# A change to a kernel

A Trainium2 kernel in raw Bass. Each change is traced through the code before it is run; then its result is given, and at the end why.

## The inputs

From the reference program:

~~~python
kernel_name = 'mk_conv_seq_d4_conv_nchw512_r2_819ffb'
~~~

The reference program's inputs, by name, type and shape:

~~~text
x: float32 [64, 256, 14, 14]
L0_conv_bn1_g: float32 [256]
L0_conv_bn1_b: float32 [256]
L0_conv_bn1_m: float32 [256]
L0_conv_bn1_v: float32 [256]
L0_conv_w_qkv_dw: float32 [256, 1, 3, 3]
L0_conv_w_qkv_pw: float32 [768, 256]
L0_conv_rel_table: float32 [169, 4]
L0_conv_w_out_dw: float32 [256, 1, 3, 3]
L0_conv_w_out_pw: float32 [256, 256]
L0_conv_bn2_g: float32 [256]
L0_conv_bn2_b: float32 [256]
L0_conv_bn2_m: float32 [256]
L0_conv_bn2_v: float32 [256]
L0_conv_w_mlp: float32 [256, 256]
L1_conv_gn_w: float32 [256]
L1_conv_gn_b: float32 [256]
L1_conv_qkv_w: float32 [768, 256]
L1_conv_qkv_b: float32 [768]
L1_conv_proj_w: float32 [256, 256]
L1_conv_proj_b: float32 [256]
L2_conv_norm_w: float32 [256]
L2_conv_norm_b: float32 [256]
L2_conv_qkv_w: float32 [768, 256]
L2_conv_qkv_b: float32 [768]
L2_conv_proj_w: float32 [256, 256]
L2_conv_proj_b: float32 [256]
L3_conv_gamma: float32 [256]
L3_conv_beta: float32 [256]
L3_conv_wq: float32 [256, 256]
L3_conv_bq: float32 [256]
L3_conv_wk: float32 [256, 256]
L3_conv_bk: float32 [256]
L3_conv_wv: float32 [256, 256]
L3_conv_bv: float32 [256]
L3_conv_wo: float32 [256, 256]
L3_conv_bo: float32 [256]
~~~

## The kernel

This version passes the check below. Parts that the changes do not touch are left out, as marked.

~~~python
import numpy as np
import concourse.bass as bass
from concourse import mybir
from contextlib import ExitStack
F32 = mybir.dt.float32
F32R = mybir.dt.float32r
I32 = mybir.dt.int32
ACT = mybir.ActivationFunctionType
ALU = mybir.AluOpType
AX = mybir.AxisListType
IMAGES, CH, SIDE = 64, 256, 14
TOK = SIDE * SIDE
HALF = TOK // 2
PAIRS = IMAGES // 2
KC = CH // 128
N2 = 2 * TOK
PAD = SIDE + 2
EPS = 1e-5
R7 = 7
T7 = R7 * R7
H0, D0 = 4, CH // 4
SCALE0 = D0 ** -0.5
H2, D2 = 8, CH // 8
SCALE2 = D2 ** -0.5
SCALE3 = CH ** -0.5
MAGIC = float(0x5F3759DF)
NEWTON = 3
SLOTS = 16
LOAD_X = -8
BN1 = (0, 1)
CONV1 = (1, 2, 4, 4, 5, 5, 6, 6, 6)
RESIZE = (7, 9)
# ... lines 33 to 36 left out
LOAD_RES = 23
# ... lines 38 to 42 left out
HOP = 62
L2_QK = ((53, 54), (57, 58))
L2_V = (55, 60)
ATT = 55
UNITS = 2 * H2
COUPLES = UNITS // 2
L2_RDEN, L2_RT, L2_REP, L2_PROJ = ATT + UNITS, 71, (72, 73), (73, 74)
GN3 = (76, 77, 77, 79)
HOP_OUT = 77
L3_V, L3_Q, L3_S, L3_T, L3_O = (81, 82, 83, 84), (85, 86), (87, 88), (89, 90), (91, 92)
STORE = 91
LAST_LAG = STORE // SLOTS
W_SHAPES = {
# ... lines 56 to 61 left out
    "v1": (128, KC, CH), "vb1_rep": (128, KC, HALF), "p1": (128, KC, CH), "pb1": (128, KC),
    "gn2_w": (128, 4), "gn2_b": (128, 4), "q2": (128, KC, CH), "k2": (128, KC, CH), "v2": (128, KC, CH),
    "qb2": (128, KC), "kb2": (128, KC), "vb2": (128, KC), "p2": (128, KC, CH), "pb2": (128, KC),
    "heads": (H2, KC, 128), "eye": (128, 128),
    "gn3_w": (128, 4), "gn3_b": (128, 4), "q3": (128, KC, CH), "k3": (128, KC, CH), "v3": (128, KC, CH),
    "o3": (128, KC, CH), "qb3": (128, KC), "kb3": (128, KC), "vb3": (128, KC), "ob3": (128, KC),
    "qb3_rep": (128, KC, HALF),
}
W_PARTS = {"kvb1": CH}
W_EARLY = ("k1", "q1", "v1", "vb1_rep", "p1", "q2", "k2", "v2", "vb2", "q3", "k3", "v3", "o3", "vb3", "qb3_rep")
SPLIT = {"kv1": 2 * CH, "q1": CH, "q2": CH, "k2": CH, "v2": CH, "v3": CH + 2, "q3": CH}
def build(nc, a):
    ctx = ExitStack()
    with ctx:
        def sb(name, shape, dt=F32):
            return ctx.enter_context(nc.sbuf_tensor(name, shape, dt))
        def sem(name):
            return ctx.enter_context(nc.semaphore(name))
        class Count:
            def __init__(self, name, per):
                self.sem, self.per = sem(name), per
            def at(self, p, k):
                return p * self.per + k
        class Bank:
            def __init__(self, name, tensor, uses):
                self.t = tensor
                self.before, fills, reads = {}, 0, 0
                self.first = uses[0][0]
                for use, f, r in uses:
                    self.before[use] = (fills, reads, f, r)
                    fills, reads = fills + f, reads + r
                self.filled, self.emptied = Count(name + "_filled", fills), Count(name + "_emptied", reads)
            def full(self, p, use):
                fills, _, f, _ = self.before[use]
                return self.filled.at(p, fills + f)
            def free(self, p, use):
                return self.emptied.at(p, self.before[use][1])
            def read(self, p, use):
                _, reads, _, r = self.before[use]
                return self.emptied.at(p, reads + r)
        def psum(name):
            return ctx.enter_context(nc.psum_tensor(name, [128, 512], F32))
# ... lines 104 to 106 left out
                w[name] = sb("w_" + name, list(shape))
        ws = {name: sb(f"ws_{name}", [128, 2, KC, columns], F32R) for name, columns in SPLIT.items()}
        bn_scale, bn_shift = sb("bn_scale", [128, 4]), sb("bn_shift", [128, 4])
        bn_v, bn_half = sb("bn_v", [128, 4]), sb("bn_half", [128, 4])
        bn_y, bn_t = sb("bn_y", [128, 4]), sb("bn_t", [128, 4])
        kvb1 = w["kvb1"]
        qb2s = sb("qb2s", [128, KC])
        pb2 = sb("pb2", [128, KC])
        qu3 = sb("qu3", [128, KC])
        ob3 = sb("ob3", [128, KC])
        bqk3 = sb("bqk3", [HALF, 1])
        x_in = sb("x_in", [128, KC, N2])
        with ExitStack() as early:
            for name in W_EARLY:
                w[name] = early.enter_context(nc.sbuf_tensor("w_" + name, list(W_SHAPES[name]), F32))
        x_res = sb("x_res", [128, KC, N2])
        xpad = sb("xpad", [128, KC, 2 * PAD, PAD])
        CR = 2 * PAD - 2
        y1 = sb("y1", [128, KC, 2 * PAD, SIDE])
        rs_d = sb("rs_d", [128, 2 * SIDE, 6])
        rs_x = sb("rs_x", [128, 2 * SIDE, R7])
        rs_e = sb("rs_e", [128, 2, 6, R7])
        yr = sb("yr", [128, KC, 2, 2, 64])
        q0 = sb("q0", [128, 2, N2])
        k0 = sb("k0", [128, 2, 2, T7])
        v0 = sb("v0", [128, 2, 2, 128])
        s0 = sb("s0", [HALF, 2, 8, T7])
        m0 = sb("m0", [HALF, 2, 8])
        d0 = sb("d0", [HALF, 2, 8])
        r0 = sb("r0", [HALF, 2, 8])
        p0 = sb("p0", [HALF, 8, 2, 64])
        pt0 = sb("pt0", [128, 2, 2, TOK])
        opad = sb("opad", [128, 2, 2 * PAD, PAD])
        y2 = sb("y2", [128, KC, 2 * PAD, SIDE])
        act0 = sb("act0", [128, KC, N2])
        x1 = sb("x1", [128, KC, N2])
        xn1 = sb("xn1", [128, KC, N2])
        xs1 = sb("xs1", [128, 2, KC, N2], F32R)
        kv = sb("kv", [HALF, 4, 2 * CH])
        nmk = sb("nmk", [HALF, 4])
        sk = sb("sk", [HALF, 4])
        rk = sb("rk", [HALF, 4])
        nmq = sb("nmq", [128, KC, 2])
        bq_less = sb("bq_less", [128, KC, 2])
        qe = sb("qe", [128, KC, N2])
# ... lines 152 to 202 left out
        def uses(*names, reads=1):
            return [(name, 1, reads) for name in names]
        ps_b = psum("ps_b")
        bank_a = Bank("l0_attention", psum("ps_a"), [
            *uses("q0", "q1", "k"), *uses("v", reads=2), *uses("s0", "s1", "t0", "t1"), *uses("o0", "o1", reads=2)])
        bank_b = Bank("l0_tail", ps_b, uses("pw0", "pw1", "mlp0", "mlp1"))
        bank_n = Bank("l2_tail", ps_b, uses("rt", "rep0", "rep1", "proj0", "proj1"))
        bank_c = Bank("l1_main", psum("ps_c"), [
            *uses("gn", "kv0", "kv1", "kv2", "kv3"), *uses("q0", "q1", "ctx0", "ctx1", reads=2), *uses("out0", "out1")])
        bank_d = Bank("l2_head", psum("ps_d"), uses("gn", "q0", "k0", "v0", "q1", "k1", "v1"))
        bank_e = Bank("l3_main", psum("ps_e"), [
            *uses("gn", "v0", "v1", "v2", "v3", "q0", "q1"), *uses("s0", "s1", reads=2), *uses("t0", "t1"),
            *uses("o0", "o1", reads=2)])
        in_turn = [use for j in range(COUPLES) for use in ((("s", j), 1, 2), (("t", j), 1, 1))]
        bank_s = (Bank("l2_even_heads", psum("ps_s"), in_turn), Bank("l2_odd_heads", psum("ps_t"), in_turn))
        bank_o = Bank("l2_heads_out", psum("ps_o"), [(0, H2 // 2, 1), (1, H2 // 2, 1)])
        weights_in = sem("weights_in")
        consts_set = sem("consts_set")
        sp_held, pool_held, dve_held = sem("sp_held"), sem("pool_held"), sem("dve_held")
        bn_steps = sem("bn_steps")
        fold_filled = sem("fold_filled")
        early_high, early_steps = sem("early_high"), sem("early_steps")
        x_loaded = Count("x_loaded", 16)
        res_loaded = Count("res_loaded", 16)
        bn1_done = Count("bn1_done", KC)
        conv1_steps = Count("conv1_steps", KC * 9)
        resize_steps = Count("resize_steps", KC * 9)
# ... lines 230 to 250 left out
        def run(eng, step):
            for t in range(-1, LAST_LAG + 1):
                step(t)
            with eng.Fori(LAST_LAG + 1, PAIRS - 1) as t:
                step(t)
            for t in range(PAIRS - 1, PAIRS + LAST_LAG):
                step(t)
        def pair_of(t, u, start):
            if start % SLOTS != u:
                return None
            p = t - start // SLOTS
            return p if not isinstance(t, int) or 0 <= p < PAIRS else None
        def linker(eng, count, p, k):
            done = [k]
            def link(ins):
                done[0] += 1
                ins.then_inc(count.sem, 1)
                eng.wait_ge(count.sem, count.at(p, done[0]))
            return link
        def has_before(p):
            return not isinstance(p, int) or p > 0
        def of_image(i):
            return slice(i * TOK, (i + 1) * TOK)
        def of_tile(i, tc):
            return slice(i * TOK + tc * HALF, i * TOK + (tc + 1) * HALF)
        def of_chunk(m):
            return slice(128 * m, 128 * (m + 1))
        def conv_images(tile, c):
            return tile[:, c].rearrange("p (i r) n -> p i r n", i=2)[:, :, 0:SIDE, :]
        def inside(tile, c):
            return tile[:, c].rearrange("p (i r) n -> p i r n", i=2)[:, :, 1:SIDE + 1, 1:SIDE + 1]
        def window(tile, c, k):
            return tile[:, c, k // 3:k // 3 + CR, k % 3:k % 3 + SIDE]
        def turned(n):
            return pt2[:, n % 2].rearrange("p c n -> p (c n)")
        def of_fold(k):
            return slice(k * CH, (k + 1) * CH)
        def early_sources():
            def parts(name, k, src, at=0):
                columns = slice(at, at + src.shape[-1])
                return ws[name][:, 0, k, columns], ws[name][:, 1, k, columns], src
            for k in range(KC):
                yield parts("kv1", k, w["k1"][:, k])
                for name in ("q1", "q2", "k2", "v2"):
                    yield parts(name, k, w[name][:, k])
            for k in range(KC):
                yield parts("kv1", k, bank_a.t[:, of_fold(k)], CH)
                yield parts("q3", k, bank_c.t[:, of_fold(k)])
                yield parts("v3", k, (bank_d, bank_e)[k].t[:, 0:CH + 2])
        WEIGHTS = 16 * len(W_SHAPES)
        CONSTS = 5
        BN_STEPS = 3 + 3 * NEWTON + 3 + 1
        FOLDS = 6
        PLAIN = KC * 5
        FOLDED = KC * 3
        EARLY_STEPS = PLAIN + FOLDED + 5
        @block.sync
        def _(sp):
            for name in W_SHAPES:
                dst = w[name][:]
                if name in W_PARTS:
                    dst = dst[..., 0:W_PARTS[name]]
                sp.dma_start(dst, a[name]).then_inc(weights_in, 16)
            sp.wait_ge(weights_in, WEIGHTS)
            def alone():
                sp.sem_inc(sp_held, 1)
            def step(t):
                for u in range(SLOTS):
                    p = pair_of(t, u, LOAD_X)
                    if p is not None:
                        sp.wait_ge(bn1_done.sem, bn1_done.at(p, 0))
                        alone()
                        sp.dma_start(x_in[:].rearrange("p c n -> p (c n)"),
                                     a["x"][bass.ds(p, 1)].rearrange("o p n -> (o p) n")).then_inc(x_loaded.sem, 16)
                    p = pair_of(t, u, LOAD_RES)
                    if p is not None:
                        sp.wait_ge(bank_b.emptied.sem, bank_b.free(p, "pw0"))
                        alone()
                        sp.dma_start(x_res[:].rearrange("p c n -> p (c n)"),
                                     a["x"][bass.ds(p, 1)].rearrange("o p n -> (o p) n")).then_inc(res_loaded.sem, 16)
                    p = pair_of(t, u, HOP)
                    if p is not None:
                        sp.wait_ge(bank_c.emptied.sem, bank_c.read(p, "out1"))
                        alone()
                        if has_before(p):
                            sp.wait_ge(bank_n.emptied.sem, bank_n.read(p - 1, "proj1"))
                            alone()
                        sp.dma_start(x2b[:], x2[:]).then_inc(hop_done.sem, 16)
                    p = pair_of(t, u, HOP_OUT)
                    if p is not None:
                        sp.wait_ge(bank_n.emptied.sem, bank_n.read(p, "proj1"))
                        alone()
                        sp.wait_ge(stored.sem, stored.at(p, 0))
                        alone()
                        sp.dma_start(out[:], x3[:]).then_inc(out_ready.sem, 16)
                    p = pair_of(t, u, STORE)
                    if p is not None:
                        sp.wait_ge(bank_e.emptied.sem, bank_e.read(p, "o1"))
                        alone()
                        sp.dma_start(a["out"][bass.ds(p, 1)].rearrange("o p n -> (o p) n"),
                                     out[:].rearrange("p c n -> p (c n)")).then_inc(stored.sem, 16)
            run(sp, step)
            sp.wait_ge(stored.sem, stored.at(PAIRS, 0))
        @block.gpsimd
        def _(pool):
            g = nc.gpsimd
            pool.wait_ge(early_steps, EARLY_STEPS)
            for tile in (xpad, opad, yr, p0, v0):
                g.memset(tile[:], 0.0).then_inc(consts_set, 1)
            pool.wait_ge(consts_set, CONSTS)
            def alone():
                pool.sem_inc(pool_held, 1)
            def resize(p, c):
                link = linker(pool, resize_steps, p, 9 * c)
                pool.wait_ge(conv1_steps.sem, conv1_steps.at(p, KC * 8 + c + 1))
                y = conv_images(y1, c)
                d = rs_d[:].rearrange("p (i r) n -> p i r n", i=2)
                x = rs_x[:].rearrange("p (i r) n -> p i r n", i=2)
                frac_x = w["frac"][:].unsqueeze(1).broadcast_to([128, 2 * SIDE, 6])
                frac_y = w["frac"][:].unsqueeze(1).unsqueeze(3).broadcast_to([128, 2, 6, R7])
                link(g.tensor_tensor(d, y[:, :, :, 1:12:2], y[:, :, :, 0:11:2], ALU.subtract))
                link(g.tensor_tensor(rs_d[:], rs_d[:], frac_x, ALU.mult))
                link(g.tensor_tensor(x[:, :, :, 0:6], y[:, :, :, 0:11:2], d, ALU.add))
                alone()
                link(g.tensor_copy(x[:, :, :, 6], y[:, :, :, 13]))
                link(g.tensor_tensor(rs_e[:], x[:, :, 1:12:2, :], x[:, :, 0:11:2, :], ALU.subtract))
                link(g.tensor_tensor(rs_e[:], rs_e[:], frac_y, ALU.mult))
                if has_before(p):
                    pool.wait_ge(bank_a.emptied.sem, bank_a.read(p - 1, "v"))
                first = yr[:, c, :, 0, 0:T7].rearrange("p i (a b) -> p i a b", a=R7)
                link(g.tensor_tensor(first[:, :, 0:6, :], x[:, :, 0:11:2, :], rs_e[:], ALU.add))
                alone()
                link(g.tensor_copy(first[:, :, 6, :], x[:, :, 13, :]))
                alone()
                link(g.tensor_copy(yr[:, c, :, 1, 0:T7], yr[:, c, :, 0, 0:T7]))
            def normalized(p, n, bank, src, dst):
                t = gn[n]
                weight, bias = w[f"gn{n}_w"], w[f"gn{n}_b"]
                link = linker(pool, t.steps, p, 0)
                pool.wait_ge(bank.emptied.sem, bank.read(p, "gn"))
                pool.wait_ge(t.done.sem, t.done.at(p, 0))
                link(g.tensor_tensor(t.t[:], t.group[:, 0], t.group[:, 0], ALU.mult))
                link(g.tensor_tensor(t.v[:], t.group[:, 1], t.t[:], ALU.subtract))
# ... lines 394 to 407 left out
                link(g.tensor_tensor(t.shift[:], bias[:], t.t[:], ALU.subtract))
                for c in range(KC):
                    for i in range(2):
                        j = 2 * c + i
                        alone()
                        g.tensor_scalar(dst[:, c, of_image(i)], src[:, c, of_image(i)], t.scale[:, j:j + 1],
                                        t.shift[:, j:j + 1], ALU.mult, ALU.add).then_inc(t.done.sem, 1)
            def step(t):
                for u in range(SLOTS):
                    for i in range(2):
                        p = pair_of(t, u, L0_SUM[i])
                        if p is not None:
                            pool.wait_ge(l0_soft_steps.sem, l0_soft_steps.at(p, 4 * (i + 1)))
                            pool.wait_ge(bank_a.emptied.sem, bank_a.free(p, "q0"))
                            g.tensor_tensor(p0[:, :, i, 0:T7], s0[:, i], r0[:, i].unsqueeze(2).broadcast_to([HALF, 8, T7]),
                                            ALU.mult).then_inc(l0_probs.sem, 1)
                    for j in range(4):
                        p = pair_of(t, u, L1_KV[j] + 1)
                        if p is not None:
                            pool.wait_ge(k_rsum.sem, k_rsum.at(p, j + 1))
                            alone()
                            g.tensor_scalar(kv[:, j, 0:CH], kv[:, j, 0:CH], rk[:, j:j + 1], None, ALU.mult).then_inc(k_scaled.sem, 1)
                    p = pair_of(t, u, L3_Q[0])
                    if p is not None:
                        pool.wait_ge(bank_e.emptied.sem, bank_e.read(p, "v3"))
                        pool.wait_ge(l3_less_steps.sem, l3_less_steps.at(p, 0))
                        alone()
                        g.tensor_scalar(rb3[:], v3t[:, :, CH], bqk3[:, 0:1], None, ALU.add).then_inc(r_ready.sem, 1)
                        pool.wait_ge(r_ready.sem, r_ready.at(p, 1))
                        alone()
                        g.tensor_scalar(rs3[:], rb3[:], SCALE3, None, ALU.mult).then_inc(r_ready.sem, 1)
                    for i in range(2):
                        p = pair_of(t, u, L3_S[i] + 1)
                        if p is not None:
                            pool.wait_ge(l3_rsum.sem, l3_rsum.at(p, i + 1))
                            for tc in range(2):
                                j = 2 * i + tc
                                alone()
                                g.tensor_scalar(e3[:, j], e3[:, j], r3[:, j:j + 1], None, ALU.mult).then_inc(p3_done.sem, 1)
                    p = pair_of(t, u, GN1[2])
                    if p is not None:
                        pool.wait_ge(bank_c.emptied.sem, bank_c.free(p, "gn"))
                        normalized(p, 1, bank_c, x1, xn1)
                    p = pair_of(t, u, GN2[2])
                    if p is not None:
                        pool.wait_ge(gn[2].low.sem, gn[2].low.at(p, 0))
                        normalized(p, 2, bank_d, x2, xn2)
                    p = pair_of(t, u, GN3[2])
                    if p is not None:
                        pool.wait_ge(bank_e.emptied.sem, bank_e.free(p, "gn"))
                        normalized(p, 3, bank_e, x3, xn3)
                    for c in range(KC):
                        p = pair_of(t, u, RESIZE[c])
                        if p is not None:
                            resize(p, c)
            run(pool, step)
        @block.scalar
        def _(act):
            s = nc.scalar
            act.wait_ge(weights_in, WEIGHTS)
            for n, (high, low, src) in enumerate(early_sources()):
                if n == PLAIN:
                    act.wait_ge(fold_filled, FOLDS)
                s.copy(high, src).then_inc(early_high, 1)
            act.wait_ge(early_steps, EARLY_STEPS)
            act.wait_ge(bn_steps, BN_STEPS)
            act.wait_ge(consts_set, CONSTS)
            def step(t):
                for u in range(SLOTS):
                    for n in range(UNITS):
                        j, bank = n // 2, bank_s[n % 2]
                        p = pair_of(t, u, ATT + 2 * j + 1)
                        if p is not None:
                            act.wait_ge(bank.filled.sem, bank.full(p, ("t", j)))
                            if j or has_before(p):
                                act.wait_ge(bank_o.filled.sem, bank_o.filled.at(p, j))
                            s.copy(turned(n), bank.t[0:HALF, 0:N2]).then_inc(bank.emptied.sem, 1)
                    for n in range(UNITS):
                        j, bank = n // 2, bank_s[n % 2]
# ... lines 487 to 496 left out
                    for c in range(KC):
                        p = pair_of(t, u, BN1[c])
                        if p is not None:
                            act.wait_ge(x_loaded.sem, x_loaded.at(p, 16))
                            if has_before(p):
                                act.wait_ge(conv1_steps.sem, conv1_steps.at(p - 1, KC * 8 + c + 1))
# ... lines 503 to 505 left out
                    for c in range(KC):
                        p = pair_of(t, u, L0_Q[c])
                        if p is not None:
                            act.wait_ge(bank_a.filled.sem, bank_a.full(p, f"q{c}"))
                            s.copy(q0[:, c], bank_a.t[:, 0:N2]).then_inc(bank_a.emptied.sem, 1)
                    p = pair_of(t, u, L0_K)
                    if p is not None:
                        act.wait_ge(bank_a.filled.sem, bank_a.full(p, "k"))
                        s.copy(k0[:].rearrange("p m i n -> p (m i n)"), bank_a.t[:, 0:4 * T7]).then_inc(bank_a.emptied.sem, 1)
                    p = pair_of(t, u, L0_V)
                    if p is not None:
# ... lines 517 to 589 left out
                    for i in range(2):
                        p = pair_of(t, u, ATT + H2 * (i + 1) + 1)
                        if p is not None:
                            act.wait_ge(bank_o.filled.sem, bank_o.full(p, i))
                            act.wait_ge(bank_n.emptied.sem, bank_n.free(p, "rt"))
                            s.copy(a2[:, i].rearrange("p c n -> p (c n)"), bank_o.t[:, 0:N2]).then_inc(bank_o.emptied.sem, 1)
                    for j in range(4):
                        p = pair_of(t, u, L3_V[j])
                        if p is not None:
                            act.wait_ge(bank_e.filled.sem, bank_e.full(p, f"v{j}"))
                            s.copy(v3t[:, j], bank_e.t[0:HALF, 0:CH + 1]).then_inc(bank_e.emptied.sem, 1)
                    for c in range(KC):
                        p = pair_of(t, u, L3_Q[c])
# ... lines 603 to 622 left out
        def _(dve):
            v = nc.vector
            def rsqrt(link, x, half, y, tmp):
                link(v.tensor_scalar(half, x, -0.5, None, ALU.mult))
                link(v.tensor_scalar(y.bitcast(I32), x.bitcast(I32), -0.5, MAGIC, ALU.mult, ALU.add))
                for _ in range(NEWTON):
                    link(v.tensor_tensor(tmp, y, y, ALU.mult))
                    link(v.tensor_tensor(tmp, tmp, half, ALU.mult))
                    link(v.scalar_tensor_tensor(out=y, in0=tmp, scalar=1.5, in1=y, op0=ALU.add, op1=ALU.mult))
            dve.wait_ge(weights_in, WEIGHTS)
            bn_done = [0]
            def bn_link(ins):
                bn_done[0] += 1
                ins.then_inc(bn_steps, 1)
                dve.wait_ge(bn_steps, bn_done[0])
            bn_link(v.tensor_scalar(bn_v[:], w["bn_v"][:], EPS, None, ALU.add))
            rsqrt(bn_link, bn_v[:], bn_half[:], bn_y[:], bn_t[:])
            bn_link(v.tensor_tensor(bn_scale[:], bn_y[:], w["bn_g"][:], ALU.mult))
            bn_link(v.tensor_tensor(bn_t[:], bn_scale[:], w["bn_m"][:], ALU.mult))
            bn_link(v.tensor_tensor(bn_shift[:], w["bn_b"][:], bn_t[:], ALU.subtract))
            bn_link(v.tensor_scalar(qb2s[:], w["qb2"][:], SCALE2, None, ALU.mult))
            assert bn_done[0] == BN_STEPS
            for n, (high, low, src) in enumerate(early_sources()):
                dve.wait_ge(early_high, n + 1 if n < PLAIN else PLAIN + FOLDED)
                v.tensor_tensor(low, src, high, ALU.subtract).then_inc(early_steps, 1)
            dve.wait_ge(fold_filled, FOLDS)
            v.tensor_copy(kvb1[:, CH:2 * CH], ps_b[0:HALF, 0:CH]).then_inc(early_steps, 1)
            v.tensor_tensor(pb2[:], bank_s[0].t[:, 0:KC], w["pb2"][:], ALU.add).then_inc(early_steps, 1)
            v.tensor_copy(qu3[:], bank_s[0].t[:, 2:2 + KC]).then_inc(early_steps, 1)
            v.tensor_tensor(ob3[:], bank_s[0].t[:, 4:4 + KC], w["ob3"][:], ALU.add).then_inc(early_steps, 1)
            v.tensor_copy(bqk3[:], bank_s[0].t[0:HALF, 6:7]).then_inc(early_steps, 1)
            dve.wait_ge(early_steps, EARLY_STEPS)
            def group_stats(p, n, src):
                t = gn[n]
                link = linker(dve, t.stat_steps, p, 8)
                dve.wait_ge(t.steps.sem, t.steps.at(p, 0))
                for j in range(4):
                    v.bn_stats(t.stats[:, j], src[:, j // 2, of_image(j % 2)]).then_inc(t.stat_steps.sem, 1)
                for j in range(4):
                    dve.wait_ge(t.stat_steps.sem, t.stat_steps.at(p, j + 1))
                    dve.sem_inc(dve_held, 1)
                    v.bn_aggr(t.mine[:, :, j], t.stats[:, j]).then_inc(t.stat_steps.sem, 1)
                dve.wait_ge(t.stat_steps.sem, t.stat_steps.at(p, 8))
                link(v.tensor_tensor(t.sq[:], t.mine[:, 0], t.mine[:, 0], ALU.mult))
                v.tensor_tensor(t.mine[:, 1], t.mine[:, 1], t.sq[:], ALU.add).then_inc(t.stats_ready.sem, 1)
            def group_means(p, n, bank):
                t = gn[n]
                dve.wait_ge(bank.filled.sem, bank.full(p, "gn"))
                dve.wait_ge(t.steps.sem, t.steps.at(p, 0))
                v.tensor_copy(t.group[:], bank.t[:, 0:8].rearrange("p (a b) -> p a b", a=2)).then_inc(bank.emptied.sem, 1)
            def step(t):
                for u in range(SLOTS):
                    for n in range(UNITS):
                        j, bank = n // 2, bank_s[n % 2]
                        p = pair_of(t, u, ATT + 2 * j)
                        if p is not None:
                            dve.wait_ge(bank.filled.sem, bank.full(p, ("s", j)))
                            v.tensor_reduce(out=nm2[:, n % 2], in_=bank.t[0:HALF, 0:N2].rearrange("p (c n) -> p c n", c=2),
                                            axis=AX.X, op=ALU.max, negate=True).then_inc(max2_done.sem, 1)
                    for i in range(2):
                        p = pair_of(t, u, L0_S[i])
                        if p is not None:
                            dve.wait_ge(bank_a.filled.sem, bank_a.full(p, f"s{i}"))
                            dve.wait_ge(l0_probs.sem, l0_probs.at(p, 0))
                            v.tensor_tensor(s0[:, i].rearrange("p (i j) n -> p i j n", i=2),
                                            bank_a.t[0:HALF, 0:8 * T7].rearrange("p (i j n) -> p i j n", i=2, j=4),
                                            w["bias0"][:, i].unsqueeze(1).broadcast_to([HALF, 2, 4, T7]),
                                            ALU.add).then_inc(bank_a.emptied.sem, 1)
                            dve.wait_ge(bank_a.emptied.sem, bank_a.read(p, f"s{i}"))
                            link = linker(dve, l0_soft_steps, p, 4 * i)
                            link(v.tensor_reduce(out=m0[:, i], in_=s0[:, i], axis=AX.X, op=ALU.max, negate=True))
                            v.tensor_tensor(s0[:, i], s0[:, i], m0[:, i].unsqueeze(2).broadcast_to([HALF, 8, T7]),
                                            ALU.add).then_inc(l0_soft_steps.sem, 1)
                        p = pair_of(t, u, L0_SUM[i])
                        if p is not None:
# ... lines 698 to 755 left out
                            v.scalar_tensor_tensor(out=x2[:, c], in0=bank_c.t[:, 0:N2], scalar=w["pb1"][:, c:c + 1],
                                                   in1=xn1[:, c], op0=ALU.add, op1=ALU.add
                                                   ).then_inc(bank_c.emptied.sem, 1)
# ... lines 759 to 832 left out
                    for k in range(9):
                        p = pair_of(t, u, CONV1[k])
                        if p is not None:
                            for c in range(KC):
                                dst, tap = y1[:, c, 0:CR], w["dw1"][:, c, k:k + 1]
                                if k == 0:
                                    dve.wait_ge(bn1_done.sem, bn1_done.at(p, c + 1))
                                    if has_before(p):
                                        dve.wait_ge(bank_a.emptied.sem, bank_a.read(p - 1, "q1"))
                                        dve.wait_ge(resize_steps.sem, resize_steps.at(p, 0))
                                    v.tensor_scalar(dst, window(xpad, c, k), tap, None, ALU.mult).then_inc(conv1_steps.sem, 1)
                                else:
                                    dve.wait_ge(conv1_steps.sem, conv1_steps.at(p, KC * (k - 1) + c + 1))
                                    v.scalar_tensor_tensor(out=dst, in0=window(xpad, c, k), scalar=tap, in1=dst,
                                                           op0=ALU.mult, op1=ALU.add).then_inc(conv1_steps.sem, 1)
                    for k in range(9):
                        p = pair_of(t, u, CONV2[k])
                        if p is not None:
                            for c in range(KC):
                                dst, tap = y2[:, c, 0:CR], w["dw2"][:, c, k:k + 1]
                                if k == 0:
                                    dve.wait_ge(bank_a.emptied.sem, bank_a.read(p, "o1"))
                                    dve.wait_ge(bank_b.emptied.sem, bank_b.free(p, "pw0"))
                                    v.tensor_scalar(dst, window(opad, c, k), tap, None, ALU.mult).then_inc(conv2_steps.sem, 1)
                                else:
                                    dve.wait_ge(conv2_steps.sem, conv2_steps.at(p, KC * (k - 1) + c + 1))
                                    v.scalar_tensor_tensor(out=dst, in0=window(opad, c, k), scalar=tap, in1=dst,
                                                           op0=ALU.mult, op1=ALU.add).then_inc(conv2_steps.sem, 1)
            run(dve, step)
        @block.tensor
        def _(pe):
            def mm(dst, lhsT, rhs, start, stop):
                return nc.tensor.matmul(dst, lhsT, rhs, start=start, stop=stop)
            def product(dst, lhsT, rhs, ks=KC):
                for k in range(ks):
                    ins = mm(dst, lhsT(k), rhs(k), k == 0, k == ks - 1)
                return ins
            def split_product(dst, lhsT, rhs):
                terms = [(k, a, b) for k in range(KC) for a, b in ((0, 0), (0, 1), (1, 0))]
                for k, a, b in terms:
                    ins = mm(dst, lhsT(a, k), rhs(b, k), (k, a, b) == terms[0], (k, a, b) == terms[-1])
                return ins
            eye = w["eye"]
            pe.wait_ge(weights_in, WEIGHTS)
            for m in range(KC):
                last = product(bank_a.t[:, m * CH:(m + 1) * CH], lambda k: w["v1"][:, k, of_chunk(m)], lambda k: w["p1"][:, k])
            last.then_inc(fold_filled, 1)
            product(ps_b[0:HALF, 0:CH], lambda k: w["vb1_rep"][:, k], lambda k: w["p1"][:, k]).then_inc(fold_filled, 1)
            for m in range(KC):
                last = product(bank_c.t[:, m * CH:(m + 1) * CH], lambda k: w["q3"][:, k, of_chunk(m)], lambda k: w["k3"][:, k])
            last.then_inc(fold_filled, 1)
            for m, t in enumerate((bank_d.t, bank_e.t)):
                product(t[:, 0:CH], lambda k: w["v3"][:, k, of_chunk(m)], lambda k: w["o3"][:, k])
                product(t[:, CH:CH + 2], lambda k: w["q3"][:, k, of_chunk(m)],
                        lambda k: w["kb3"][:, k:k + 1].broadcast_to([128, 2])).then_inc(fold_filled, 1)
            for m in range(KC):
                product(bank_s[0].t[:, m:m + 1], lambda k: w["p2"][:, k, of_chunk(m)], lambda k: w["vb2"][:, k:k + 1])
                product(bank_s[0].t[:, 2 + m:3 + m], lambda k: w["k3"][:, k, of_chunk(m)], lambda k: w["qb3"][:, k:k + 1])
                product(bank_s[0].t[:, 4 + m:5 + m], lambda k: w["o3"][:, k, of_chunk(m)], lambda k: w["vb3"][:, k:k + 1])
            product(bank_s[0].t[0:HALF, 6:7], lambda k: w["qb3_rep"][:, k], lambda k: w["kb3"][:, k:k + 1]).then_inc(fold_filled, 1)
            pe.wait_ge(early_steps, EARLY_STEPS)
            pe.wait_ge(consts_set, CONSTS)
            def scores2(p, j):
                i, c = 2 * j // H2, 2 * j % H2 // 4
                for bank in bank_s:
                    pe.wait_ge(bank.emptied.sem, bank.free(p, ("s", j)))
                if j == 0:
                    pe.wait_ge(bank_d.emptied.sem, bank_d.read(p, "k0"))
                if j == 2:
                    pe.wait_ge(bank_d.emptied.sem, bank_d.read(p, "k1"))
                for tc in range(2):
                    for b in range(2):
                        r = 32 * ((2 * j + b) % 4)
                        last = mm(bank_s[b].t[0:HALF, of_image(tc)], q2[r:r + 32, c, of_tile(i, tc)],
                                  k2[r:r + 32, c, of_image(i)], True, True)
                        if tc == 1:
                            last.then_inc(bank_s[b].filled.sem, 1)
            def turn2(p, n):
                bank = bank_s[n % 2]
                pe.wait_ge(bank.emptied.sem, bank.read(p, ("s", n // 2)))
                for tc in range(2):
                    for sc in range(2):
                        last = nc.tensor.transpose(bank.t[0:HALF, of_tile(sc, tc)],
                                                   e2[:, n % 2, tc, sc * HALF:(sc + 1) * HALF], eye[0:HALF, 0:HALF])
                last.then_inc(bank.filled.sem, 1)
            def values2(p, j):
                i, c = 2 * j // H2, 2 * j % H2 // 4
                if j % 4 == 0:
                    pe.wait_ge(bank_o.emptied.sem, bank_o.free(p, i))
                    pe.wait_ge(bank_d.emptied.sem, bank_d.read(p, f"v{i}"))
                for bank in bank_s:
                    pe.wait_ge(bank.emptied.sem, bank.read(p, ("t", j)))
                for sc in range(2):
                    for b in range(2):
                        h = (2 * j + b) % H2
                        r = 32 * (h % 4)
                        last = mm(bank_o.t[r:r + 32, of_image(c)], v2[:, i, sc, 32 * h:32 * h + 32], pt2[:, b, sc],
                                  sc == 0, sc == 1)
                last.then_inc(bank_o.filled.sem, 1)
            def step(t):
                for u in range(SLOTS):
                    for n in range(UNITS):
                        p = pair_of(t, u, ATT + n // 2 * 2 + 1)
                        if p is not None:
                            turn2(p, n)
                    for j in range(COUPLES):
                        p = pair_of(t, u, ATT + 2 * j)
                        if p is not None:
                            scores2(p, j)
                    for c in range(KC):
                        p = pair_of(t, u, L0_Q[c])
# ... lines 944 to 1012 left out
                                          lambda b, k: ws["kv1"][:, b, k]).then_inc(bank_c.filled.sem, 1)
# ... lines 1014 to 1093 left out
                                          lambda b, k: ws["v3"][:, b, k]).then_inc(bank_e.filled.sem, 1)
# ... lines 1095 to 1126 left out
def rows(x):
    return np.ascontiguousarray(np.moveaxis(x.reshape(KC, 128, *x.shape[1:]), 0, 1))
# ... lines 1129 to 1174 left out
def kernel(**inputs):
    import concourse.bacc as bacc
    from concourse.bass_utils import run_bass_kernel_spmd
    nc = bacc.Bacc("TRN2", target_bir_lowering=False, num_devices=1)
    arrays = {f"in_{k}": v for k, v in laid_out({k: np.asarray(v) for k, v in inputs.items()}).items()}
    a = {k[3:]: nc.dram_tensor(k, v.shape, mybir.dt.from_np(v.dtype), kind="ExternalInput").ap() for k, v in arrays.items()}
    a["out"] = nc.dram_tensor("out_pairs", (PAIRS, 128, KC * N2), F32, kind="ExternalOutput").ap()
    build(nc, a)
    r = run_bass_kernel_spmd(nc, [arrays], core_ids=[0])
    got = r.results[0]["out_pairs"].reshape(PAIRS, 128, KC, 2, TOK)
    return np.ascontiguousarray(got.transpose(0, 3, 2, 1, 4)).reshape(IMAGES, CH, SIDE, SIDE)
~~~

## The check

Each version is built for the chip and then run in the instruction-level simulator with its race detector on. The run must end, and the outputs must be finite and agree with the reference within bounds. A version can fail by a data race, a semaphore race, a deadlock, NaN or inf, wrong values, a read of memory that it has not written, or a refusal by the build. The simulator fills memory that was never written with NaN and refuses most reads of bytes that still belong to an earlier tile. The race detector takes semaphore waits and drains, with what follows from them, as order. Queue order serves between TensorE's matmuls and transposes, except in the row-tile case below; on another engine it does not order a compute instruction's write after an earlier compute instruction's read, whatever the distance. It also counts as data races, when nothing orders them, two engines on one PSUM bank and 32-partition quadrant, reads included; two matmuls from different row tiles of one tiling mode into one bank and quadrant; and two Pool instructions in which different Q7 cores both read or both write the same 16 partitions, the cores being counted from each operand's start partition. A wait on an engine's compute instruction covers its earlier compute instructions. Most reads of SBUF or PSUM bytes last written under another tensor's name are refused, padding included.

## Change 1, to the kernel above

~~~diff
--- before.py
+++ after.py
@@ -68,6 +68,9 @@
     "qb3_rep": (128, KC, HALF),
 }
 W_PARTS = {"kvb1": CH}
+W_FIRST = ("bn_g", "bn_b", "bn_m", "bn_v", "dw1", "frac")
+W_BY_ACT = ("q0", "k0", "v0", "bias0", "dw2", "o0", "mlp0", "gn1_w", "gn1_b", "group32", "group8", "kvb1", "pb1",
+            "gn2_w", "gn2_b", "kb2", "pb2", "heads", "gn3_w", "gn3_b", "ob3")
 W_EARLY = ("k1", "q1", "v1", "vb1_rep", "p1", "q2", "k2", "v2", "vb2", "q3", "k3", "v3", "o3", "vb3", "qb3_rep")
 SPLIT = {"kv1": 2 * CH, "q1": CH, "q2": CH, "k2": CH, "v2": CH, "v3": CH + 2, "q3": CH}
 def build(nc, a):
@@ -116,9 +119,6 @@
         ob3 = sb("ob3", [128, KC])
         bqk3 = sb("bqk3", [HALF, 1])
         x_in = sb("x_in", [128, KC, N2])
-        with ExitStack() as early:
-            for name in W_EARLY:
-                w[name] = early.enter_context(nc.sbuf_tensor("w_" + name, list(W_SHAPES[name]), F32))
         x_res = sb("x_res", [128, KC, N2])
         xpad = sb("xpad", [128, KC, 2 * PAD, PAD])
         CR = 2 * PAD - 2
@@ -139,6 +139,9 @@
         opad = sb("opad", [128, 2, 2 * PAD, PAD])
         y2 = sb("y2", [128, KC, 2 * PAD, SIDE])
         act0 = sb("act0", [128, KC, N2])
+        with ExitStack() as early:
+            for name in W_EARLY:
+                w[name] = early.enter_context(nc.sbuf_tensor("w_" + name, list(W_SHAPES[name]), F32))
         x1 = sb("x1", [128, KC, N2])
         xn1 = sb("xn1", [128, KC, N2])
         xs1 = sb("xs1", [128, 2, KC, N2], F32R)
@@ -216,7 +219,8 @@
         in_turn = [use for j in range(COUPLES) for use in ((("s", j), 1, 2), (("t", j), 1, 1))]
         bank_s = (Bank("l2_even_heads", psum("ps_s"), in_turn), Bank("l2_odd_heads", psum("ps_t"), in_turn))
         bank_o = Bank("l2_heads_out", psum("ps_o"), [(0, H2 // 2, 1), (1, H2 // 2, 1)])
-        weights_in = sem("weights_in")
+        first_in, weights_in = sem("first_in"), sem("weights_in")
+        act_held = sem("act_held")
         consts_set = sem("consts_set")
         sp_held, pool_held, dve_held = sem("sp_held"), sem("pool_held"), sem("dve_held")
         bn_steps = sem("bn_steps")
@@ -294,34 +298,38 @@
                 for name in ("q1", "q2", "k2", "v2"):
                     yield parts(name, k, w[name][:, k])
             for k in range(KC):
-                yield parts("kv1", k, bank_a.t[:, of_fold(k)], CH)
-                yield parts("q3", k, bank_c.t[:, of_fold(k)])
-                yield parts("v3", k, (bank_d, bank_e)[k].t[:, 0:CH + 2])
-        WEIGHTS = 16 * len(W_SHAPES)
+                yield parts("kv1", k, bank_c.t[:, of_fold(k)], CH)
+                yield parts("q3", k, bank_d.t[:, of_fold(k)])
+                yield parts("v3", k, (bank_e.t, bank_s[1].t)[k][:, 0:CH + 2])
+        FIRST = 16 * len(W_FIRST)
+        WEIGHTS = 16 * (len(W_SHAPES) - len(W_FIRST))
         CONSTS = 5
-        BN_STEPS = 3 + 3 * NEWTON + 3 + 1
+        BN_STEPS = 3 + 3 * NEWTON + 3
         FOLDS = 6
+        EARLY_PE, EARLY_ACT, EARLY_DVE, EARLY_USED = (0, 0), (0, 2), (0, 7), (2, 0)
         PLAIN = KC * 5
         FOLDED = KC * 3
-        EARLY_STEPS = PLAIN + FOLDED + 5
+        EARLY_STEPS = PLAIN + FOLDED + 6
         @block.sync
         def _(sp):
+            def load_x(p):
+                sp.dma_start(x_in[:].rearrange("p c n -> p (c n)"),
+                             a["x"][bass.ds(p, 1)].rearrange("o p n -> (o p) n")).then_inc(x_loaded.sem, 16)
+            for name in W_FIRST:
+                sp.dma_start(w[name][:], a[name]).then_inc(first_in, 16)
+            load_x(0)
             for name in W_SHAPES:
-                dst = w[name][:]
-                if name in W_PARTS:
-                    dst = dst[..., 0:W_PARTS[name]]
-                sp.dma_start(dst, a[name]).then_inc(weights_in, 16)
-            sp.wait_ge(weights_in, WEIGHTS)
+                if name not in W_FIRST + W_BY_ACT:
+                    sp.dma_start(w[name][:], a[name]).then_inc(weights_in, 16)
             def alone():
                 sp.sem_inc(sp_held, 1)
             def step(t):
                 for u in range(SLOTS):
                     p = pair_of(t, u, LOAD_X)
-                    if p is not None:
+                    if p is not None and has_before(p):
                         sp.wait_ge(bn1_done.sem, bn1_done.at(p, 0))
                         alone()
-                        sp.dma_start(x_in[:].rearrange("p c n -> p (c n)"),
-                                     a["x"][bass.ds(p, 1)].rearrange("o p n -> (o p) n")).then_inc(x_loaded.sem, 16)
+                        load_x(p)
                     p = pair_of(t, u, LOAD_RES)
                     if p is not None:
                         sp.wait_ge(bank_b.emptied.sem, bank_b.free(p, "pw0"))
@@ -354,10 +362,10 @@
         @block.gpsimd
         def _(pool):
             g = nc.gpsimd
-            pool.wait_ge(early_steps, EARLY_STEPS)
             for tile in (xpad, opad, yr, p0, v0):
                 g.memset(tile[:], 0.0).then_inc(consts_set, 1)
             pool.wait_ge(consts_set, CONSTS)
+            pool.wait_ge(first_in, FIRST)
             def alone():
                 pool.sem_inc(pool_held, 1)
             def resize(p, c):
@@ -414,6 +422,9 @@
                                         t.shift[:, j:j + 1], ALU.mult, ALU.add).then_inc(t.done.sem, 1)
             def step(t):
                 for u in range(SLOTS):
+                    if isinstance(t, int) and (t, u) == EARLY_USED:
+                        pool.wait_ge(weights_in, WEIGHTS)
+                        pool.wait_ge(early_steps, EARLY_STEPS)
                     for i in range(2):
                         p = pair_of(t, u, L0_SUM[i])
                         if p is not None:
@@ -464,16 +475,25 @@
         @block.scalar
         def _(act):
             s = nc.scalar
-            act.wait_ge(weights_in, WEIGHTS)
-            for n, (high, low, src) in enumerate(early_sources()):
-                if n == PLAIN:
-                    act.wait_ge(fold_filled, FOLDS)
-                s.copy(high, src).then_inc(early_high, 1)
-            act.wait_ge(early_steps, EARLY_STEPS)
+            for name in W_SHAPES:
+                if name in W_BY_ACT:
+                    dst = w[name][:]
+                    if name in W_PARTS:
+                        dst = dst[..., 0:W_PARTS[name]]
+                    s.dma_start(dst, a[name]).then_inc(weights_in, 16)
             act.wait_ge(bn_steps, BN_STEPS)
             act.wait_ge(consts_set, CONSTS)
+            def split_weights():
+                act.wait_ge(weights_in, WEIGHTS)
+                for n, (high, low, src) in enumerate(early_sources()):
+                    if n == PLAIN:
+                        act.wait_ge(fold_filled, FOLDS)
+                    s.copy(high, src).then_inc(early_high, 1)
+                act.wait_ge(early_steps, EARLY_STEPS)
             def step(t):
                 for u in range(SLOTS):
+                    if isinstance(t, int) and (t, u) == EARLY_ACT:
+                        split_weights()
                     for n in range(UNITS):
                         j, bank = n // 2, bank_s[n % 2]
                         p = pair_of(t, u, ATT + 2 * j + 1)
@@ -629,7 +649,7 @@
                     link(v.tensor_tensor(tmp, y, y, ALU.mult))
                     link(v.tensor_tensor(tmp, tmp, half, ALU.mult))
                     link(v.scalar_tensor_tensor(out=y, in0=tmp, scalar=1.5, in1=y, op0=ALU.add, op1=ALU.mult))
-            dve.wait_ge(weights_in, WEIGHTS)
+            dve.wait_ge(first_in, FIRST)
             bn_done = [0]
             def bn_link(ins):
                 bn_done[0] += 1
@@ -640,18 +660,20 @@
             bn_link(v.tensor_tensor(bn_scale[:], bn_y[:], w["bn_g"][:], ALU.mult))
             bn_link(v.tensor_tensor(bn_t[:], bn_scale[:], w["bn_m"][:], ALU.mult))
             bn_link(v.tensor_tensor(bn_shift[:], w["bn_b"][:], bn_t[:], ALU.subtract))
-            bn_link(v.tensor_scalar(qb2s[:], w["qb2"][:], SCALE2, None, ALU.mult))
             assert bn_done[0] == BN_STEPS
-            for n, (high, low, src) in enumerate(early_sources()):
-                dve.wait_ge(early_high, n + 1 if n < PLAIN else PLAIN + FOLDED)
-                v.tensor_tensor(low, src, high, ALU.subtract).then_inc(early_steps, 1)
-            dve.wait_ge(fold_filled, FOLDS)
-            v.tensor_copy(kvb1[:, CH:2 * CH], ps_b[0:HALF, 0:CH]).then_inc(early_steps, 1)
-            v.tensor_tensor(pb2[:], bank_s[0].t[:, 0:KC], w["pb2"][:], ALU.add).then_inc(early_steps, 1)
-            v.tensor_copy(qu3[:], bank_s[0].t[:, 2:2 + KC]).then_inc(early_steps, 1)
-            v.tensor_tensor(ob3[:], bank_s[0].t[:, 4:4 + KC], w["ob3"][:], ALU.add).then_inc(early_steps, 1)
-            v.tensor_copy(bqk3[:], bank_s[0].t[0:HALF, 6:7]).then_inc(early_steps, 1)
-            dve.wait_ge(early_steps, EARLY_STEPS)
+            def split_weights():
+                dve.wait_ge(weights_in, WEIGHTS)
+                v.tensor_scalar(qb2s[:], w["qb2"][:], SCALE2, None, ALU.mult).then_inc(early_steps, 1)
+                for n, (high, low, src) in enumerate(early_sources()):
+                    dve.wait_ge(early_high, n + 1 if n < PLAIN else PLAIN + FOLDED)
+                    v.tensor_tensor(low, src, high, ALU.subtract).then_inc(early_steps, 1)
+                dve.wait_ge(fold_filled, FOLDS)
+                v.tensor_copy(kvb1[:, CH:2 * CH], bank_o.t[0:HALF, 0:CH]).then_inc(early_steps, 1)
+                v.tensor_tensor(pb2[:], bank_s[0].t[:, 0:KC], w["pb2"][:], ALU.add).then_inc(early_steps, 1)
+                v.tensor_copy(qu3[:], bank_s[0].t[:, 2:2 + KC]).then_inc(early_steps, 1)
+                v.tensor_tensor(ob3[:], bank_s[0].t[:, 4:4 + KC], w["ob3"][:], ALU.add).then_inc(early_steps, 1)
+                v.tensor_copy(bqk3[:], bank_s[0].t[0:HALF, 6:7]).then_inc(early_steps, 1)
+                dve.wait_ge(early_steps, EARLY_STEPS)
             def group_stats(p, n, src):
                 t = gn[n]
                 link = linker(dve, t.stat_steps, p, 8)
@@ -672,6 +694,8 @@
                 v.tensor_copy(t.group[:], bank.t[:, 0:8].rearrange("p (a b) -> p a b", a=2)).then_inc(bank.emptied.sem, 1)
             def step(t):
                 for u in range(SLOTS):
+                    if isinstance(t, int) and (t, u) == EARLY_DVE:
+                        split_weights()
                     for n in range(UNITS):
                         j, bank = n // 2, bank_s[n % 2]
                         p = pair_of(t, u, ATT + 2 * j)
@@ -873,24 +897,24 @@
                     ins = mm(dst, lhsT(a, k), rhs(b, k), (k, a, b) == terms[0], (k, a, b) == terms[-1])
                 return ins
             eye = w["eye"]
-            pe.wait_ge(weights_in, WEIGHTS)
-            for m in range(KC):
-                last = product(bank_a.t[:, m * CH:(m + 1) * CH], lambda k: w["v1"][:, k, of_chunk(m)], lambda k: w["p1"][:, k])
-            last.then_inc(fold_filled, 1)
-            product(ps_b[0:HALF, 0:CH], lambda k: w["vb1_rep"][:, k], lambda k: w["p1"][:, k]).then_inc(fold_filled, 1)
-            for m in range(KC):
-                last = product(bank_c.t[:, m * CH:(m + 1) * CH], lambda k: w["q3"][:, k, of_chunk(m)], lambda k: w["k3"][:, k])
-            last.then_inc(fold_filled, 1)
-            for m, t in enumerate((bank_d.t, bank_e.t)):
-                product(t[:, 0:CH], lambda k: w["v3"][:, k, of_chunk(m)], lambda k: w["o3"][:, k])
-                product(t[:, CH:CH + 2], lambda k: w["q3"][:, k, of_chunk(m)],
-                        lambda k: w["kb3"][:, k:k + 1].broadcast_to([128, 2])).then_inc(fold_filled, 1)
-            for m in range(KC):
-                product(bank_s[0].t[:, m:m + 1], lambda k: w["p2"][:, k, of_chunk(m)], lambda k: w["vb2"][:, k:k + 1])
-                product(bank_s[0].t[:, 2 + m:3 + m], lambda k: w["k3"][:, k, of_chunk(m)], lambda k: w["qb3"][:, k:k + 1])
-                product(bank_s[0].t[:, 4 + m:5 + m], lambda k: w["o3"][:, k, of_chunk(m)], lambda k: w["vb3"][:, k:k + 1])
-            product(bank_s[0].t[0:HALF, 6:7], lambda k: w["qb3_rep"][:, k], lambda k: w["kb3"][:, k:k + 1]).then_inc(fold_filled, 1)
-            pe.wait_ge(early_steps, EARLY_STEPS)
+            def fold_weights():
+                pe.wait_ge(weights_in, WEIGHTS)
+                for m in range(KC):
+                    last = product(bank_c.t[:, m * CH:(m + 1) * CH], lambda k: w["v1"][:, k, of_chunk(m)], lambda k: w["p1"][:, k])
+                last.then_inc(fold_filled, 1)
+                product(bank_o.t[0:HALF, 0:CH], lambda k: w["vb1_rep"][:, k], lambda k: w["p1"][:, k]).then_inc(fold_filled, 1)
+                for m in range(KC):
+                    last = product(bank_d.t[:, m * CH:(m + 1) * CH], lambda k: w["q3"][:, k, of_chunk(m)], lambda k: w["k3"][:, k])
+                last.then_inc(fold_filled, 1)
+                for m, t in enumerate((bank_e.t, bank_s[1].t)):
+                    product(t[:, 0:CH], lambda k: w["v3"][:, k, of_chunk(m)], lambda k: w["o3"][:, k])
+                    product(t[:, CH:CH + 2], lambda k: w["q3"][:, k, of_chunk(m)],
+                            lambda k: w["kb3"][:, k:k + 1].broadcast_to([128, 2])).then_inc(fold_filled, 1)
+                for m in range(KC):
+                    product(bank_s[0].t[:, m:m + 1], lambda k: w["p2"][:, k, of_chunk(m)], lambda k: w["vb2"][:, k:k + 1])
+                    product(bank_s[0].t[:, 2 + m:3 + m], lambda k: w["k3"][:, k, of_chunk(m)], lambda k: w["qb3"][:, k:k + 1])
+                    product(bank_s[0].t[:, 4 + m:5 + m], lambda k: w["o3"][:, k, of_chunk(m)], lambda k: w["vb3"][:, k:k + 1])
+                product(bank_s[0].t[0:HALF, 6:7], lambda k: w["qb3_rep"][:, k], lambda k: w["kb3"][:, k:k + 1]).then_inc(fold_filled, 1)
             pe.wait_ge(consts_set, CONSTS)
             def scores2(p, j):
                 i, c = 2 * j // H2, 2 * j % H2 // 4
@@ -931,6 +955,10 @@
                 last.then_inc(bank_o.filled.sem, 1)
             def step(t):
                 for u in range(SLOTS):
+                    if isinstance(t, int) and (t, u) == EARLY_PE:
+                        fold_weights()
+                    if isinstance(t, int) and (t, u) == EARLY_USED:
+                        pe.wait_ge(early_steps, EARLY_STEPS)
                     for n in range(UNITS):
                         p = pair_of(t, u, ATT + n // 2 * 2 + 1)
                         if p is not None:
~~~

### Trace

1. The diff, hunk by hunk.
- `W_FIRST` (6 names) and `W_BY_ACT` split the weight loads.
- The `early` stack moves from after `x_in` to after `act0`, so `W_EARLY` now lies under `x1`, `xn1`, `xs1`, `kv` and onward.
- New semaphores are `first_in` and `act_held`.
- Fold sources move: kv1 from bank_a to bank_c, q3 from bank_c to bank_d, v3 from d/e to e/`bank_s[1]`. `FIRST`, `WEIGHTS`, `BN_STEPS` and `EARLY_STEPS` change.
- SP loads the first weights, x of pair 0, then part of the rest. Its wait on `weights_in` goes, and `LOAD_X` skips pair 0.
- Pool's memsets lose the `early_steps` wait. `first_in` is added, and waits appear at (2,0).
- ACT issues DMAs; its split moves to (0,2).
- DVE waits for `first_in`; its split moves to (0,7).
- PE's fold moves to (0,0), with the vb1 fold in bank_o instead of ps_b; its `early_steps` wait moves to (2,0).

2. Do the loads add up? SP issues names not in `W_FIRST + W_BY_ACT`, and ACT those in `W_BY_ACT`. The two tuples share no name. Together with `W_FIRST` each name is loaded once, so `weights_in` ends at 16*(len-6) = `WEIGHTS` and `first_in` at 96. Both are awaited only at the full total, and no partial count is used although two queues increment `weights_in`. `kvb1`, the only `W_PARTS` name, is in `W_BY_ACT`, where the slice is kept. Plain fp32 DMAs from ACT are legal HWDGE. `act_held` has no printed use.

3. Counts. bn: 1 (EPS) + 2 + 9 + 3 = 15, and `BN_STEPS` = 3+9+3 = 15. `early_steps`: qb2s 1 + 16 splits + 5 = 22 = 10+6+6. `fold_filled`: c, o, d, e, s1, s0 = 6.

4. Are the hooks reached exactly once? `run` calls `step` with ints -1..5, then a loop register from 6, then ints from 31. (0,0), (0,2), (0,7) and (2,0) each occur once as ints. At t=-1 only `LOAD_X` could name a pair (-8//16 = -1, so p=0 at u=8), and it is now skipped because `load_x(0)` ran before. At t=0, u=8, p=1 waits for `bn1_done` >= 2, after ACT has read pair 0. `x_loaded` is 16 for pair 0 before a second DMA can be issued.

5. Can the new placement deadlock? PE at (0,0) waits for weights only, with `consts_set` just before. ACT does BN1 at u=0 and 1 for pair 0 (needing `x_loaded` 16, `bn_steps` 15, consts 5), then at u=2 waits for weights, makes ten copies, waits for `fold_filled` 6, makes six copies, and waits for `early_steps` 22. DVE at u=1..6 runs CONV1 for pair 0; the CONV1 slots (1,2,4,4,5,5,6,6,6) all precede 7 and need only `bn1_done` 1 and 2, given before ACT's u=2. At u=7 DVE performs its 22 steps from `early_high` and `fold_filled`. Nothing there waits for Pool beyond the memsets, whose block now waits for no early step. Had DVE's hook needed a later ACT slot, a cycle would form; all such slots lie beyond.

6. Are weights read before they arrive? DVE before (0,7) uses the bn weights and `dw1`, both under `first_in`. Pool before (2,0) uses `frac`, also under `first_in`. Pool's gn weights are read in `normalized` behind `bank.read(p,"gn")`, which DVE gives after its own `weights_in` wait. ACT before (0,2) does BN1, whose activation line is left out; its scale and shift belong to `bn_steps`. PE waits for weights at (0,0), ahead of all its layers. `bias0` and `dw2` are used by DVE only after resize (slots 7 and 9), hence after slot 7.

7. Does the overlay clash? `W_EARLY` holds 11*2048 + 2*784 + 2*8 = 24112 bytes. `x1`, `xn1`, `xs1`, `kv`, the small tiles and `qe` cover about 23.9 KB, so perhaps a further tile is touched. The memset tiles `xpad`, `opad`, `yr`, `p0`, `v0` and the target `x_res` all precede the `early` stack, so dropping Pool's and SP's waits leaves them free. Pair 0's `x_res` DMA waits for a zero count and can go early, but its bytes are no longer shared. First writers of the overlaid tiles belong to later stages; their exact slots are partly left out. ACT and DVE write only after their own `early_steps` 22, which follows PE's reads (`fold_filled`), ACT's reads (`early_high` 16) and DVE's own. Pool writes `xn1` after DVE's bank_c "gn" evacuation and its own hook. SP's hop waits for bank_c's `out1`. The space peak stays bounded: many KB of permanent tiles (x2, x2b, q2, k2, out and so on) follow `act0`, so the temporary 24 KB does not set it.

8. PSUM conflicts during the early work? PE continues after the fold into bank_a while ACT and DVE still read fold results. Those now sit in c, o, d, e, s0 and s1, and bank_a and ps_b are free of them. ACT reads folded sources only at `fold_filled` 6. DVE reads c, d, e and s1 at `early_high` 16, after ACT's last copy, and ACT then only waits. DVE's reads of o and s0 meet no ACT access. Can PE overwrite bank_c first? Its wait at (2,0) precedes slot 32, and the group-norm product further depends on statistics that DVE makes after (0,7); that PE line is left out. The other banks start later.

9. Does a later read need bytes that the fold used to write in bank_a or ps_b? The printed bank_a reads (0:392, 0:196, 0:392 on 98 rows) lie within the q products' 128 by 392. The v read is left out. Each group opens with a start flag, so the bits left by the fold do not matter; the Trainium skill's PSUM page says that a first matmul overwrites. In `bank_s[1]` the second group of two columns starts after the first is finished, so clearing the bits loses nothing. Its shape is [128,512], enough for 258 columns, and in bank_d the two folds fill exactly 512.

10. Neighbours. `qb2s` loses its bn link but increments `early_steps`, and its readers on ACT pass 22 first. DVE's split writes distinct tiles and ends with the full wait. `kvb1`'s second half is written by DVE after `weights_in`, on columns apart from the DMA's. The removed SP wait guarded only `x_res` and the tiles discussed.

11. Weighing. No fault was found on the printed lines. The riskiest new access is PE writing bank_a and ps_b, and Pool the padded tiles, before their own `early_steps` waits at (2,0). It is closed by the moved fold banks and by the `early` stack opening after `act0`; the later reuse is closed by `dve.wait_ge(early_steps, EARLY_STEPS)` and the (2,0) waits. The residual risk lies in hidden slots. The forecast is a pass.

Verdict before the run: it passes the check (chance of passing: 88 in 100).

### Result

The version passed the check. It also gave the right result on a Trainium2 chip.

## Why change 1 passed

A near version failed with a data race:

~~~text
RaceCondition: Single-core race (core 0)
READ(w_frac) without proper synchronization with prior op WRITE(w_frac) that updates weights_in to 112, but this READ only waited on weights_in >= 0. The prior op is SDMA packets on HWDGE queue of SP (qSPDynamicHW) engines 0,1,2,3,4,5,6,7,8,9,10,11,12,13,14,15 (#6 on engine 0).
Prior Instruction I-58 :  SP DMACopy out=[dt.float32@w_frac_set:[[6, 128], [1, 6]]] in=[dt.float32@in_frac_set:[[6, 128], [1, 6]]] queue=qSPDynamicHW mode=Copy oob_is_err=True cce_op=AluOpType.bypass single_packet=False ant_dge_precooked=True  update:S[weights_in]+=16
[cut]
~~~

From that version to this one:

~~~diff
--- before.py
+++ after.py
@@ -69,5 +69,5 @@
 }
 W_PARTS = {"kvb1": CH}
-W_FIRST = ("bn_g", "bn_b", "bn_m", "bn_v", "dw1")
+W_FIRST = ("bn_g", "bn_b", "bn_m", "bn_v", "dw1", "frac")
 W_BY_ACT = ("q0", "k0", "v0", "bias0", "dw2", "o0", "mlp0", "gn1_w", "gn1_b", "group32", "group8", "kvb1", "pb1",
             "gn2_w", "gn2_b", "kb2", "pb2", "heads", "gn3_w", "gn3_b", "ob3")
@@ -366,4 +366,5 @@
                 g.memset(tile[:], 0.0).then_inc(consts_set, 1)
             pool.wait_ge(consts_set, CONSTS)
+            pool.wait_ge(first_in, FIRST)
             def alone():
                 pool.sem_inc(pool_held, 1)
@@ -422,4 +423,7 @@
             def step(t):
                 for u in range(SLOTS):
+                    if isinstance(t, int) and (t, u) == EARLY_USED:
+                        pool.wait_ge(weights_in, WEIGHTS)
+                        pool.wait_ge(early_steps, EARLY_STEPS)
                     for i in range(2):
                         p = pair_of(t, u, L0_SUM[i])
~~~

The easiest place to break was `frac`, Pool's first weight. The earlier kernel protected it with `pool.wait_ge(early_steps, EARLY_STEPS)`, a chain resting on the full `weights_in` count; the change removes that wait from Pool's start.

In the near version `frac` was outside `W_FIRST`, so its DMA incremented `weights_in`. For pair 0, `resize` waits for another engine only through `conv1_steps`. DVE supplies those 18 increments for pair 0 by slot 6, having waited for `first_in`; its own `weights_in` wait comes only at (0,7). Hence nothing ordered the `frac` load before Pool's multiply. The message names exactly this: a read of `w_frac` against the SP DMA that takes `weights_in` to 112, with a wait of only 0.

The passing version places `frac` in `W_FIRST` and adds `pool.wait_ge(first_in, FIRST)`, with `FIRST` = 16 × 6 = 96, the full total. The deciding rule is in the Trainium skill's DMA page: only the full increment says that all data landed. By the code, DVE's `first_in` wait followed by `conv1_steps` likely orders the read as well, once `frac` is in `W_FIRST`; that half alone is not run.

The trace in hindsight. The forecast was right. Step 6 decided it: it listed which weights each engine reads before its early hook and put `frac` under `first_in`. Step 11 named PE's writes to bank_a and ps_b and Pool's to the padded tiles as riskiest, while the near run points at `frac`. Steps 7, 8 and 9 rested on left-out lines: the first writers of the overlaid tiles, the first bank_c product and the v read of bank_a; step 6 did so for the BN1 activation line. The recounts hold: 15 bn steps, 22 early steps, 6 folds, and 24112 bytes of early weights against 23952 for the printed tiles through `qe`. The pass settles these doubts for the simulator; the reported chip run gave right values too, which shows no ordering by itself.

To carry over. When a start-up wait for all weights is split into an early and a late semaphore, list for every engine each weight it reads before its late wait, and check that this weight's DMA counts on a semaphore whose full total orders that read, directly or through another engine.
